# A change to a kernel

A Trainium2 kernel in raw Bass. Each change is traced through the code before it is run; then its result is given, and at the end why.

## The inputs

From the reference program:

~~~python
kernel_name = 'mk_metaformer_d2_conv_nhwc96_4aa879'
~~~

The reference program's inputs, by name, type and shape:

~~~text
x: float32 [16, 64, 64, 96]
L0_conv_W1: float32 [384, 96]
L0_conv_b1: float32 [384]
L0_conv_W2: float32 [96, 384]
L0_conv_b2: float32 [96]
L0_conv_coef: float32 [384, 3]
L0_ffn_W1: float32 [384, 96]
L0_ffn_b1: float32 [384]
L0_ffn_W2: float32 [96, 384]
L0_ffn_b2: float32 [96]
L1_conv_W_in: float32 [384, 96]
L1_conv_conv_w: float32 [192, 3]
L1_conv_conv_b: float32 [192]
L1_conv_W_x: float32 [38, 192]
L1_conv_W_dt: float32 [192, 6]
L1_conv_b_dt: float32 [192]
L1_conv_A_log: float32 [192, 16]
L1_conv_D: float32 [192]
L1_conv_W_out: float32 [96, 192]
L1_ffn_W1: float32 [384, 96]
L1_ffn_b1: float32 [384]
L1_ffn_W2: float32 [96, 384]
L1_ffn_b2: float32 [96]
~~~

## The kernel

This version passes the check below. Parts that the changes do not touch are left out, as marked.

~~~python
from contextlib import ExitStack
import concourse.bass as bass
from concourse import mybir
F32 = mybir.dt.float32
F16 = mybir.dt.float16
BF16 = mybir.dt.bfloat16
E5M2 = mybir.dt.float8e5
ACT = mybir.ActivationFunctionType
ALU = mybir.AluOpType
AX_X = mybir.AxisListType.X
SIDE = 64
C = 96
# ... lines 13 to 15 left out
BANK = 512
GRID = 100
class Chain:
    def __init__(self, eng, sem):
        self.eng, self.sem, self.base, self.n = eng, sem, 0, 0
# ... lines 21 to 39 left out
def conv_layer(nc, x, x_out, w, consts):
# ... lines 41 to 44 left out
    GROUPS = GRID // GC
# ... lines 46 to 49 left out
    ROWS = SIDE // PIECES
# ... lines 51 to 55 left out
    with ExitStack() as ctx:
        def sb(name, shape, dt=F32):
            return ctx.enter_context(nc.sbuf_tensor("conv_" + name, shape, dt))
        def sem(name):
            return ctx.enter_context(nc.semaphore("conv_" + name))
        ps = ctx.enter_context(nc.psum_tensor("conv_ps", [128, 8, BANK], F32))
# ... lines 62 to 99 left out
        normed_ready = sem("normed_ready")
# ... lines 101 to 147 left out
        def _(dve):
# ... lines 149 to 166 left out
            def rows_of(p):
                return slice(p * ROWS, (p + 1) * ROWS)
            def centre(b, p):
                rows = rows_of(p)
# ... lines 171 to 177 left out
            def variance(b, p):
                rows = rows_of(p)
                dve.wait_ge(squared, b * PIECES + p + 1)
                v.tensor_reduce(var_sums[:, rows], squares[:, rows, :], AX_X, ALU.add).then_inc(varied, 1)
            def scale(b, p):
                rows = rows_of(p)
# ... lines 184 to 241 left out
        def _(act):
            s_ = nc.scalar
            for k in (1, 2, 3, 4, 6):
                act.sem_inc(emptied[k], 1)
            def square_of(b, p):
                rows = slice(p * ROWS, (p + 1) * ROWS)
                act.wait_ge(centred, b * PIECES + p + 1)
                s_.activation(squares[:, rows, :], normed[:, rows, :], ACT.Square).then_inc(squared, 1)
            def root_of(b, p):
                rows = slice(p * ROWS, (p + 1) * ROWS)
                act.wait_ge(varied, b * PIECES + p + 1)
                s_.activation(stds[:, rows], var_sums[:, rows], ACT.Sqrt, bias=eps[:, 0:1],
                              scale=1.0 / C).then_inc(rooted, 1)
# ... lines 255 to 262 left out
            def pair(b, q, first=False):
# ... lines 264 to 311 left out
        def _(pe):
# ... lines 313 to 334 left out
            def mix(b, q, odd):
                pe.wait_ge(emptied[4], nth(b, 4, q * 2 + odd) + 2)
                pe.wait_ge(emptied[5 + odd], nth(b, 5 + odd, q) + 1)
                for i in range(GC):
                    at = ps[0:GRID, 5 + odd, i * C:(i + 1) * C]
# ... lines 340 to 344 left out
            with pe.Fori(0, images) as b:
# ... lines 346 to 364 left out
                last = GROUPS // 2 - 1
# ... lines 366 to 386 left out
def quantized_mlp(nc, name, x, x_out, w, ident_dram):
# ... lines 388 to 390 left out
    GROUPS = tokens // GROUP
    EPS = 1e-5
    U = 8
# ... lines 394 to 397 left out
    with ExitStack() as ctx:
        def sb(label, shape, dt=F32):
            return ctx.enter_context(nc.sbuf_tensor(f"{name}_{label}", shape, dt))
        def sem(label):
            return ctx.enter_context(nc.semaphore(f"{name}_{label}"))
        ps = ctx.enter_context(nc.psum_tensor(f"{name}_ps", [128, 8, BANK], F32))
# ... lines 404 to 425 left out
        ident = sb("ident", [128, 128])
        eps = sb("eps", [128, 1])
        weights_loaded = sem("weights_loaded")
        weights_ready = sem("weights_ready")
# ... lines 430 to 433 left out
        normed_ready = sem("normed_ready")
# ... lines 435 to 442 left out
        result_ready = sem("result_ready")
# ... lines 444 to 456 left out
        def _(sp):
# ... lines 458 to 477 left out
            last = GROUPS - U
# ... lines 479 to 489 left out
        def _(dve):
# ... lines 491 to 496 left out
            v.tensor_copy(w2_q[:], w2_f[:], saturate=False).then_inc(weights_ready, 1)
# ... lines 498 to 500 left out
            v.tensor_copy(b2_q[:], b2_8[:]).then_inc(weights_ready, 1)
# ... lines 502 to 512 left out
            def normalize(q, k):
                g, s = q * U + k, k % U
                dve.wait_ge(stds_ready, g + 1)
                own.done(v.reciprocal(rstds[:], stds[:, s % 2, :]))
                for i in range(PER):
                    ins = v.tensor_scalar(normed[:, s % 2, i, :], tok[:, s, i, :], moments[:, s % 2, i, 0:1],
                                          rstds[:, i:i + 1], ALU.subtract, ALU.mult)
                    own.mark(ins) if i < PER - 1 else ins.then_inc(normed_ready, 1)
# ... lines 521 to 543 left out
        def _(act):
            s_ = nc.scalar
            def root(q, k):
                g, s = q * U + k, k % U
                act.wait_ge(moments_ready, g + 1)
                s_.activation(stds[:, s % 2, :], moments[:, s % 2, :, 1], ACT.Sqrt, bias=eps[:, 0:1]).then_inc(stds_ready, 1)
            def to_h16(q, k, j):
# ... lines 551 to 554 left out
                s_.copy(h_16[:, k % 2, j, :], ps[:, H_BANK + j, :]).then_inc(h16_ready, 1)
            def quantize(q, k):
                s = k % U
                s_.activation(x_q[:, s % 2, :], ps[0:C, T_BANK + s % 2, :], ACT.Copy, saturate=False).then_inc(xq_ready, 1)
# ... lines 559 to 582 left out
        def _(pool):
            def add(q, k):
                g, s = q * U + k, k % U
                pool.wait_ge(o16_ready, g + 1 + SEED)
                pool.wait_ge(result_ready, g + 1)
                nc.gpsimd.tensor_tensor(y_16[:, s % 2, :, :], o_16[:, s % 2, :, :],
                                        b2_q[:].unsqueeze(1).to_broadcast([128, PER, C]), ALU.add).then_inc(y16_ready, 1)
                pool.wait_ge(y16_ready, g + 1 + SEED)
                nc.gpsimd.tensor_tensor(tok[:, s, :, :], tok[:, s, :, :], y_16[:, s % 2, :, :],
                                        ALU.add).then_inc(result_ready, 1)
            pool.sem_inc(result_ready, SEED)
            pool.sem_inc(y16_ready, SEED)
            pool.wait_ge(weights_ready, 3)
# ... lines 596 to 599 left out
        def _(pe):
            t = nc.tensor
            def transpose(q, k):
                s = k % U
                for i in range(PER):
                    ins = t.transpose(ps[0:C, T_BANK + s % 2, i * 128:(i + 1) * 128], normed[:, s % 2, i, :], ident[:])
                ins.then_inc(transposed, 1)
            def first(q, k):
# ... lines 608 to 619 left out
            pe.wait_ge(weights_ready, 3)
            pe.wait_ge(normed_ready, 1)
            transpose(0, 0)
            def step(q, k, g):
                at = q * U + k
                if has(g, 0):
                    pe.wait_ge(xq_ready, at + 1)
                    if g != 0:
                        pe.wait_ge(h16_ready, at * HB)
                if has(g, 2):
                    pe.wait_ge(hq_ready, at - 1 + SEED)
                if has(g, -1):
                    pe.wait_ge(normed_ready, at + 2)
                    transpose(q, k + 1)
                if has(g, 0):
                    first(q, k)
                if has(g, 2):
                    if g is not None and g >= GROUPS:
# ... lines 638 to 644 stand in the diff
    CHUNKS = TOKENS // T
    PER = T // 128
    D = 192
    JB = D // 64
    N = 16
    R = 6
    TAPS = 3
    HALO = TAPS - 1
    EPS = 1e-6
# ... lines 654 to 661 stand in the diff
    out_c = x_out.rearrange("b h w c -> (b h w) c").rearrange("(g p i) c -> g p i c", p=128, i=PER)
    with ExitStack() as ctx:
        def sb(label, shape, dt=F32):
            return ctx.enter_context(nc.sbuf_tensor(f"mamba_{label}", shape, dt))
        def sem(label):
            return ctx.enter_context(nc.semaphore(f"mamba_{label}"))
        ps = ctx.enter_context(nc.psum_tensor("mamba_ps", [128, 8, BANK], F32))
        B_BANK, DECAY_BANK, BANK_7 = 3, 4, 7
# ... lines 670 to 679 left out
        u_t = sb("u_t", [C, 2, HALO + T])
        u_tail = sb("u_tail", [C, 2, 2, HALO])
        raw = sb("raw", [128, 2, JB, T])
# ... lines 683 to 711 stand in the diff
        w_dt = sb("w_dt", [4 * N + 2 * R, JB, 128])
        b_dt = sb("b_dt", [128, JB])
# ... lines 714 to 721 left out
        weights_ready = sem("weights_ready")
# ... lines 723 to 731 left out
        normed_ready = sem("normed_ready")
# ... lines 733 to 736 left out
        raw_read = sem("raw_read")
        xc_ready = sem("xc_ready")
# ... lines 739 to 764 stand in the diff
        projected = sem("projected")
        result_ready = sem("result_ready")
        settled = sem("settled")
        loads = []
        for b in range(2):
            on = slice(64 * b, 64 * b + 64)
            wx = w["w_x_t"].rearrange("(j k) o -> k j o", k=64)
            loads += [(w_x[on, :, 16 * b:16 * b + N], wx[:, :, R:R + N]),
# ... lines 773 to 777 left out
                      (a_log[on, :, :], w["a_log"].rearrange("(j k) n -> k j n", k=64)),
                      (conv_b[on, :], w["conv_b"].rearrange("(j k) -> k j", k=64)),
# ... lines 780 to 787 stand in the diff
            return (n % CHUNKS + CHUNKS - 1) // CHUNKS
        def over_chunks(eng, body, tail=1):
            body(0, True, False)
            with eng.Fori(1, COUNT - tail) as n:
                body(n, False, False)
            for n in range(COUNT - tail, COUNT):
# ... lines 794 to 796 left out
        def wait_past(eng, sem, value):
            if not isinstance(value, int) or value > 0:
                eng.wait_ge(sem, value)
        def settle(eng):
            eng.sem_inc(settled, 1)
        def spread_of(m, b, what):
            return spread[:, bass.ds(m % 2, 1), b, what, :, :].rearrange("p s j t -> p (s j) t")
        @block.sync
        def _(sp):
# ... lines 806 to 814 left out
            def store(n):
                sp.wait_ge(result_ready, n * 2 + 2 + SEED)
# ... lines 817 to 831 stand in the diff
                        sp.dma_start(spread[64 * q:64 * q + 64, bass.ds(m % 2, 1), b, :, j, :]
                                     .rearrange("p s a t -> p (s a) t"),
                                     raw[64 * b:64 * b + 64, :, j, :]).then_inc(spread_loaded, 16)
# ... lines 835 to 862 stand in the diff
                        sp.wait_ge(tokens_loaded, (n + SLOTS - 1) * 32)
                        load(n + SLOTS - 1)
            over_chunks(sp, body, 3)
            store(COUNT - 1)
            sp.wait_ge(stored, 32 * COUNT)
        @block.vector
        def _(dve):
# ... lines 870 to 872 left out
            v.memset(carry[:, 0, :, :], 0.0).then_inc(cleared, 1)
            v.memset(u_tail[:, 0, :, :], 0.0).then_inc(cleared, 1)
            v.memset(u_t[:, :, T:T + HALO], 0.0).then_inc(cleared, 1)
# ... lines 876 to 882 stand in the diff
                v.tensor_tensor(w_taps[:, k, :], w_in[:, 0:D], conv_w[:, k, :], ALU.mult).then_inc(weights_ready, 1)
            dve.wait_ge(a_ready, 1)
            for q in range(2):
# ... lines 886 to 892 stand in the diff
                dve.wait_ge(tokens_loaded, (m + 1) * 32)
# ... lines 894 to 901 left out
            def inflow_of(n, i):
                u = n * N + i
# ... lines 904 to 922 stand in the diff
                v.tensor_tensor(gated[:], ps[:, 0:JB, :], slot(gate, n, 2).rearrange("p s j t -> p (s j) t"),
                                ALU.mult).then_inc(gated_ready, 1)
            def to_result(n, half):
                dve.wait_ge(projected, n * 2 + half + 1)
                out = slot(tok, n, SLOTS)[:, :, :, 2 * half:2 * half + 2, :].rearrange("p s b i c -> p (s b) i c")
# ... lines 928 to 934 stand in the diff
                for i in range(N):
                    if i < N - 1:
# ... lines 937 to 950 stand in the diff
            for half in range(2):
                to_result(COUNT - 1, half)
        @block.scalar
        def _(act):
# ... lines 955 to 961 stand in the diff
                act.wait_ge(log_var_ready, m + 1)
                s_.activation(guess[:], log_var[:], ACT.Exp, scale=-0.5).then_inc(guess_ready, 1)
            def normalize(m):
                act.wait_ge(rstds_ready, m + 1)
                wait_past(act, transposed, m * 2)
                settle(act)
                tokens = slot(tok, m, SLOTS).rearrange("p s b i c -> p (s b i) c")
                for i in range(2 * PER):
                    ins = s_.activation(normed[:].rearrange("p b i c -> p (b i) c")[:, i, :], tokens[:, i, :],
                                        ACT.Identity, bias=shift[:, i:i + 1], scale=rstds[:, i:i + 1])
                ins.then_inc(normed_ready, 1)
            def to_u(m, b):
                act.wait_ge(transposed, m * 2 + b + 1)
                if b == 0:
                    s_.copy(u_tail[:, 1, :, :], u_t[:, :, T:T + HALO]).then_inc(tail_saved, 1)
                    act.wait_ge(tail_saved, m + 1)
                    s_.copy(u_t[:, :, 0:HALO], u_tail[:, bass.ds(fresh(m), 1), :, :].rearrange("c s b h -> c (s b) h"))
                s_.copy(u_t[:, b, HALO:HALO + T].rearrange("c (p i) -> c i p", i=PER),
                        ps[0:C, BANK_7, :].rearrange("c (i p) -> c i p", i=PER)).then_inc(u_ready[b], 1)
            def to_raw(m, at):
                act.wait_ge(raw_summed, m * 2 * JB + at + 1)
                k = IN_ORDER[at]
                bias = conv_b[:, k:k + 1] if k < JB else 0.0
# ... lines 985 to 990 stand in the diff
                nc.scalar.preload_act_table_set("natural_log_exp_and_others")
# ... lines 992 to 1015 stand in the diff
                    act.wait_ge(spread_loaded, (n + 1) * REPS * 16)
                for j in range(JB):
                    if j != 1:
                        wait_past(act, state_ready, (u - 1) * JB + max(2, j + 1))
                        settle(act)
# ... lines 1021 to 1024 left out
            guess_root(0)
            normalize(0)
            to_u(0, 0)
            to_u(0, 1)
            for k in range(2 * JB):
# ... lines 1030 to 1066 stand in the diff
            g_ = nc.gpsimd
            g_.memset(ones[:], 1.0).then_inc(newton_ready, 1)
            pool.wait_ge(newton_ready, 1)
            def variances(m):
                pool.wait_ge(moments_ready, m + 1)
                settle(pool)
                g_.tensor_scalar(var_eps[:], moments[:, :, 1], 1.0, EPS, ALU.mult, ALU.add).then_inc(var_ready, 1)
            def refine(m):
                pool.wait_ge(guess_ready, m + 1)
                steps = m * 5 + 1
                g_.tensor_tensor(newton[:], guess[:], guess[:], ALU.mult).then_inc(newton_ready, 1)
                pool.wait_ge(newton_ready, steps + 1)
                g_.tensor_tensor(newton[:], newton[:], var_eps[:], ALU.mult).then_inc(newton_ready, 1)
                pool.wait_ge(newton_ready, steps + 2)
                settle(pool)
                g_.tensor_scalar(newton[:], newton[:], 0.5, -1.5, ALU.mult, ALU.add).then_inc(newton_ready, 1)
                pool.wait_ge(newton_ready, steps + 3)
                g_.tensor_tensor(newton[:], newton[:], guess[:], ALU.mult).then_inc(newton_ready, 1)
                pool.wait_ge(newton_ready, steps + 4)
# ... lines 1086 to 1163 stand in the diff
                    ins = t.transpose(ps[0:C, BANK_7, i * 128:(i + 1) * 128], normed[:, b, i, :], ident[:])
                ins.then_inc(transposed, 1)
            def project_in(m, at):
                k = IN_ORDER[at]
                if at == 0:
                    pe.wait_ge(u_ready[0], m + 1)
                    pe.wait_ge(u_ready[1], m + 1)
                else:
                    pe.wait_ge(raw_read, m * 2 * JB + at)
                j = k % JB
                for b in range(2):
                    rows = slice(64 * b, 64 * b + 64)
                    if k < JB:
                        for tap in range(TAPS):
                            ins = t.matmul(ps[rows, BANK_7, :], w_taps[:, tap, j * 64:(j + 1) * 64],
                                           u_t[:, b, tap:tap + T], start=tap == 0, stop=tap == TAPS - 1)
                    else:
# ... lines 1181 to 1191 stand in the diff
                ins.then_inc(dbc_summed, 1)
            def project_v(m, j):
                if j == 0:
                    pe.wait_ge(dbc_ready, m + 1)
                else:
# ... lines 1197 to 1222 stand in the diff
                    for j in range(JB):
                        ins = t.matmul(ps[:, BANK_7, i * 2 * C:(i + 1) * 2 * C],
                                       gated[:, j, :].rearrange("d (p i) -> d i p", i=PER)[:, 2 * half + i, :],
                                       w_out[:, j, :], start=j == 0, stop=j == JB - 1)
                ins.then_inc(projected, 1)
            for b in range(2):
# ... lines 1229 to 1277 stand in the diff
            project_out(COUNT - 1, 1)
def kernel(**inputs):
    import numpy as np
# ... lines 1281 to 1284 left out
    def given(name, a):
        a = np.ascontiguousarray(a)
        arrays["in_" + name] = a
        return nc.dram_tensor("in_" + name, a.shape, mybir.dt.from_np(a.dtype), kind="ExternalInput").ap()
# ... lines 1289 to 1300 left out
    def mlp(layer):
        a = {k: np.asarray(inputs[f"L{layer}_ffn_{k}"]) for k in ("W1", "b1", "W2", "b2")}
        return {"w1_t": given(f"mlp{layer}_w1_t", a["W1"].T), "b1": given(f"mlp{layer}_b1", a["b1"]),
                "w2_t": given(f"mlp{layer}_w2_t", a["W2"].T), "b2": given(f"mlp{layer}_b2", a["b2"])}
    mlps = mlp(0), mlp(1)
    names = {"w_in_t": "W_in", "conv_w_t": "conv_w", "w_x_t": "W_x", "w_dt_t": "W_dt", "w_out_t": "W_out",
             "conv_b": "conv_b", "b_dt": "b_dt", "a_log": "A_log", "d": "D"}
    mamba = {}
# ... lines 1309 to 1325 stand in the diff
~~~

## The check

Each version is built for the chip and then run in the instruction-level simulator with its race detector on. The run must end, and the outputs must be finite and agree with the reference within bounds. A version can fail by a data race, a semaphore race, a deadlock, NaN or inf, wrong values, a read of memory that it has not written, or a refusal by the build. The simulator fills memory that was never written with NaN and refuses most reads of bytes that still belong to an earlier tile.

## Change 1, to the kernel above

~~~diff
--- before.py
+++ after.py
@@ -638,7 +638,7 @@
                         pe.wait_ge(o16_ready, g - 3 + SEED)
                     second(q, k - 2)
             over_steps(pe, step)
-def mamba_layer(nc, x, x_out, w, ident_dram, select_dram, c_rows):
+def mamba_layer(nc, x, x_out, w, ident_dram, bc_rows):
     images = x.shape[0]
     PAIRS = images // 2
     T = BANK
@@ -654,8 +654,9 @@
     COUNT = PAIRS * CHUNKS
     SLOTS = 4
     IN_ORDER = (0, 3, 1, 4, 2, 5)
-    PARTS = 4
+    STATES = 8
     C_SLOTS = 4
+    DVE_J = 2
     REPS = 4 * JB
     SEED = 2
     x_c = x.rearrange("b h w c -> (b h w) c").rearrange("(g p i) c -> g p i c", p=128, i=PER)
@@ -683,29 +684,23 @@
         xc = sb("xc", [128, JB, T])
         gate = sb("gate", [128, 2, JB, T])
         dbc = sb("dbc", [4 * N + 2 * R, T])
-        rest = sb("rest", [2 * N, T])
-        mid = sb("mid", [2 * N, T], BF16)
-        b_parts = sb("b_parts", [6 * N, 2, T], BF16)
         pos = raw[:, 0, :, :]
         e = raw[:, 1, :, :]
         logs = sb("logs", [128, JB, T])
         back = sb("back", [128, JB, T])
         spread = sb("spread", [128, 2, 2, 2, JB, T])
         inflow = sb("inflow", [128, 2, JB, T])
-        state = sb("state", [128, 2, JB, T])
-        select_f = state[0:6 * N, :, :, :].rearrange("p a j t -> p (a j t)")[:, 0:N * 128].rearrange(
-            "p (n k) -> p n k", n=N)
+        state = sb("state", [128, STATES, JB, T])
+        conv_w = state[0:C, 0, :, :].rearrange("p j t -> p (j t)")[:, 0:TAPS * D].rearrange("p (k d) -> p k d", k=TAPS)
+        b_all = sb("b_all", [128, C_SLOTS, T])
         c_all = sb("c_all", [128, C_SLOTS, T])
-        part = sb("part", [128, PARTS, JB, T])
         gated = sb("gated", [128, JB, T])
         carry = sb("carry", [128, 2, N, JB])
         ones = sb("ones", [128, JB])
         ident = sb("ident", [128, 128])
         fold = sb("fold", [128, 64])
         d_diag = sb("d_diag", [128, JB, 128])
-        select = sb("select", [6 * N, N, 128], BF16)
         w_in = sb("w_in", [C, 2 * D])
-        conv_w = sb("conv_w", [C, TAPS, D])
         w_taps = sb("w_taps", [C, TAPS, D])
         conv_b = sb("conv_b", [128, JB])
         w_x = sb("w_x", [128, JB, 4 * N + 2 * R])
@@ -739,26 +734,25 @@
         gate_ready = sem("gate_ready")
         dbc_summed = sem("dbc_summed")
         dbc_ready = sem("dbc_ready")
-        hi_ready = sem("hi_ready")
-        rest_ready = sem("rest_ready")
-        mid_ready = sem("mid_ready")
-        parts_ready = sem("parts_ready")
-        low_ready = sem("low_ready")
-        c_stored = sem("c_stored")
+        bc_stored = sem("bc_stored")
+        b_loaded = [sem(f"b{s}_loaded") for s in range(C_SLOTS)]
         c_loaded = [sem(f"c{s}_loaded") for s in range(C_SLOTS)]
         v_summed = sem("v_summed")
         v_read = sem("v_read")
         e_ready = sem("e_ready")
-        log_ready = sem("log_ready")
-        back_ready = sem("back_ready")
-        sum_ready = sem("sum_ready")
+        one_ready = sem("one_ready")
+        terms_ready = sem("terms_ready")
+        delta_summed = sem("delta_summed")
         delta_ready = sem("delta_ready")
         dx_ready = sem("dx_ready")
         spread_loaded = sem("spread_loaded")
-        b_broadcast = sem("b_broadcast")
+        b_copied = sem("b_copied")
+        skipped = sem("skipped")
         decay_ready = sem("decay_ready")
         inflow_ready = sem("inflow_ready")
+        inflow_2_ready = sem("inflow_2_ready")
         state_ready = sem("state_ready")
+        carry_saved = sem("carry_saved")
         part_ready = sem("part_ready")
         part_summed = sem("part_summed")
         gated_ready = sem("gated_ready")
@@ -780,8 +774,8 @@
                       (b_dt[on, :], w["b_dt"].rearrange("(j k) -> k j", k=64)),
                       (d_skip[on, :], w["d"].rearrange("(j k) -> k j", k=64)),
                       (fold[on, :], ident_dram[0:64, 0:64])]
-        loads += [(w_in[:], w["w_in_t"]), (ident[:], ident_dram), (select_f, select_dram),
-                  (conv_w[:], w["conv_w_t"].partition_broadcast(C))]
+        loads += [(w_in[:], w["w_in_t"]), (ident[:], ident_dram),
+                  (conv_w, w["conv_w_t"].partition_broadcast(C))]
         LOADED = 16 * len(loads)
         block = ctx.enter_context(nc.Block())
         def fresh(n):
@@ -817,15 +811,20 @@
                 for b in range(2):
                     sp.dma_start(out_c[address(n, b)].rearrange("g p i c -> p g i c"),
                                  slot(tok, n, SLOTS)[:, :, b, :, :]).then_inc(stored, 16)
-            def store_c(m):
+            def store_bc(m):
                 sp.wait_ge(dbc_ready, m + 1)
-                sp.dma_start(c_rows[bass.ds(m % 2, 1)].rearrange("s r t -> (s r) t"), dbc[2 * N:4 * N, :]
-                             ).then_inc(c_stored, 16)
+                sp.dma_start(bc_rows[bass.ds(m % 2, 1)].rearrange("s r t -> (s r) t"), dbc[0:4 * N, :]
+                             ).then_inc(bc_stored, 16)
+            def rows_of(m, i, first):
+                at = first + (i % 2) * N + i // 2 * 2
+                rows = bc_rows[bass.ds(m % 2, 1), at:at + 2, :]
+                return rows.rearrange("s q t -> (s q) t").unsqueeze(1).to_broadcast([2, 64, T])
+            def load_b(m, i):
+                sp.dma_start(b_all[:, i % C_SLOTS, :], rows_of(m, i, 0)).then_inc(b_loaded[i % C_SLOTS], 16)
             def load_c(m, i):
-                rows = c_rows[bass.ds(m % 2, 1), (i % 2) * N + i // 2 * 2:(i % 2) * N + i // 2 * 2 + 2, :]
-                rows = rows.rearrange("s q t -> (s q) t").unsqueeze(1).to_broadcast([2, 64, T])
-                sp.dma_start(c_all[:, i % C_SLOTS, :], rows).then_inc(c_loaded[i % C_SLOTS], 16)
+                sp.dma_start(c_all[:, i % C_SLOTS, :], rows_of(m, i, 2 * N)).then_inc(c_loaded[i % C_SLOTS], 16)
             def spread_out(m, j):
+                sp.wait_ge(delta_ready, m * JB + j + 1)
                 sp.wait_ge(dx_ready, m * JB + j + 1)
                 for b in range(2):
                     for q in range(2):
@@ -835,28 +834,36 @@
             for n in range(SLOTS):
                 load(n)
                 sp.wait_ge(tokens_loaded, (n + 1) * 32)
-            store_c(0)
-            sp.wait_ge(c_stored, 16)
+            store_bc(0)
+            sp.wait_ge(bc_stored, 16)
             for i in range(C_SLOTS):
+                load_b(0, i)
                 load_c(0, i)
             for j in range(JB):
                 spread_out(0, j)
+            sp.wait_ge(b_copied, 1)
+            sp.wait_ge(inflow_2_ready, 1)
+            load_b(0, C_SLOTS)
             def body(n, first, last):
                 for i in range(N):
+                    if i == 7 and not last:
+                        store_bc(n + 1)
+                    if i == N - C_SLOTS - 1 and not last:
+                        sp.wait_ge(bc_stored, (n + 2) * 16)
+                        settle(sp)
                     if i < N - C_SLOTS or not last:
-                        if i == N - C_SLOTS:
-                            sp.wait_ge(c_stored, (n + 2) * 16)
-                            settle(sp)
                         sp.wait_ge(part_ready, n * N + i + 1)
                         if i < N - C_SLOTS:
                             load_c(n, i + C_SLOTS)
                         else:
                             load_c(n + 1, i + C_SLOTS - N)
-                    if i == 8 and not last:
-                        store_c(n + 1)
-                    if i in (10, 11, 12) and not last:
-                        spread_out(n + 1, i - 10)
-                    if i == 13 and not first:
+                    if i < N - C_SLOTS - 1:
+                        load_b(n, i + C_SLOTS + 1)
+                    elif not last:
+                        load_b(n + 1, i + C_SLOTS + 1 - N)
+                    if i in (11, 12, 13) and not last:
+                        spread_out(n + 1, i - 11)
+                    if i == 14 and not first:
                         store(n - 1)
                     if i == 15 and not first and not (isinstance(n, int) and n + SLOTS - 1 >= COUNT):
                         sp.wait_ge(stored, n * 32)
@@ -876,7 +883,6 @@
             v.memset(w_out[:], 0.0).then_inc(cleared, 1)
             dve.sem_inc(result_ready, SEED)
             dve.wait_ge(weights_loaded, LOADED)
-            v.tensor_copy(select[:], select_f).then_inc(weights_ready, 1)
             for j in range(JB):
                 v.tensor_scalar(d_diag[:, j, :], ident[:], d_skip[:, j:j + 1], None, ALU.mult).then_inc(weights_ready, 1)
             for k in range(TAPS):
@@ -886,7 +892,7 @@
                 on = slice(64 * q, 64 * q + 64)
                 v.tensor_scalar(a_neg[on, :, :], a_exp[on, :, :].rearrange("p j (h q) -> p q j h", q=2)[:, q],
                                 -1.0, None, ALU.mult).then_inc(weights_ready, 1)
-            dve.wait_ge(weights_ready, 1)
+            dve.wait_ge(weights_ready, 2 + JB + TAPS)
             def tokens_of(m):
                 return slot(tok, m, SLOTS).rearrange("p s b i c -> p (s b i) c")
             def statistics(m):
@@ -904,19 +910,25 @@
                 if i == 0:
                     dve.wait_ge(spread_loaded, (n + 1) * REPS * 16)
                 wait_past(dve, state_ready, (u - 1) * JB)
-                dve.wait_ge(b_broadcast, u + 1)
-                v.tensor_tensor(inflow[:, i % 2, :, :], spread_of(n, i % 2, 1),
-                                ps[:, B_BANK, :].unsqueeze(1).to_broadcast([128, JB, T]),
+                dve.wait_ge(b_copied, u + 1)
+                v.tensor_tensor(inflow[:, i % 2, 0:DVE_J, :], spread_of(n, i % 2, 1)[:, 0:DVE_J, :],
+                                ps[:, B_BANK, :].unsqueeze(1).to_broadcast([128, DVE_J, T]),
                                 ALU.mult).then_inc(inflow_ready, 1)
             def scan(n, i):
                 u = n * N + i
-                wait_past(dve, part_ready, u - 1)
+                wait_past(dve, part_summed, (u - STATES) // 2 + 1 if isinstance(u, int)
+                          else n * (N // 2) + (i - STATES) // 2 + 1)
                 dve.wait_ge(decay_ready, u + 1)
                 dve.wait_ge(inflow_ready, u + 1)
                 for j in range(JB):
+                    if j == DVE_J:
+                        dve.wait_ge(inflow_2_ready, u + 1)
                     start = carry[:, bass.ds(fresh(n), 1), i, j:j + 1].rearrange("p a b -> p (a b)")
-                    v.tensor_tensor_scan(state[:, i % 2, j, :], ps[:, DECAY_BANK + j, :], inflow[:, i % 2, j, :],
+                    v.tensor_tensor_scan(state[:, i % STATES, j, :], ps[:, DECAY_BANK + j, :], inflow[:, i % 2, j, :],
                                          start, ALU.mult, ALU.add).then_inc(state_ready, 1)
+            def to_dx(m, j):
+                dve.wait_ge(delta_ready, m * JB + j + 1)
+                v.tensor_tensor(raw[:, 1, j, :], ps[:, BANK_7, :], xc[:, j, :], ALU.mult).then_inc(dx_ready, 1)
             def to_gated(n):
                 dve.wait_ge(gate_ready, n + 1)
                 dve.wait_ge(part_summed, (n + 1) * (N // 2))
@@ -928,7 +940,8 @@
                 v.tensor_tensor(out, out, ps[:, BANK_7, 0:4 * C].rearrange("p (i b c) -> p b i c", i=2, b=2),
                                 ALU.add).then_inc(result_ready, 1)
             statistics(0)
-            dve.wait_ge(normed_ready, 1)
+            for j in range(JB):
+                to_dx(0, j)
             statistics(1)
             inflow_of(0, 0)
             def body(n, first, last):
@@ -937,14 +950,19 @@
                         inflow_of(n, i + 1)
                     elif not last:
                         inflow_of(n + 1, 0)
-                    if i == 2 and not first:
+                    if i == 3 and not first:
                         to_gated(n - 1)
                     scan(n, i)
-                    if i == 3 and not (isinstance(n, int) and n + 2 >= COUNT):
+                    if i == 8 and not (isinstance(n, int) and n + 2 >= COUNT):
                         statistics(n + 2)
-                    if i == 7 and not first:
+                    if i == 11 and not last:
+                        to_dx(n + 1, 0)
+                    if i == 12 and not last:
+                        to_dx(n + 1, 1)
+                        to_dx(n + 1, 2)
+                    if i == 13 and not first:
                         to_result(n - 1, 0)
-                    if i == 12 and not first:
+                    if i == 14 and not first:
                         to_result(n - 1, 1)
             over_chunks(dve, body, 2)
             to_gated(COUNT - 1)
@@ -955,7 +973,7 @@
             s_ = nc.scalar
             act.wait_ge(weights_loaded, LOADED)
             s_.activation(a_exp[:], a_log[:], ACT.Exp).then_inc(a_ready, 1)
-            act.wait_ge(weights_ready, 3 + JB + TAPS)
+            act.wait_ge(weights_ready, 2 + JB + TAPS)
             def guess_root(m):
                 act.wait_ge(var_ready, m + 1)
                 s_.activation(log_var[:], var_eps[:], ACT.Ln).then_inc(log_var_ready, 1)
@@ -985,6 +1003,7 @@
                 s_.activation(raw[:, k // JB, k % JB, :], ps[:, BANK_7, :], ACT.Identity, bias=bias).then_inc(raw_read, 1)
             def silus(m):
                 act.wait_ge(raw_read, (m + 1) * 2 * JB)
+                wait_past(act, skipped, m)
                 s_.activation(xc[:], raw[:, 0, :, :], ACT.Silu).then_inc(xc_ready, 1)
                 s_.activation(slot(gate, m, 2).rearrange("p s j t -> p (s j) t"), raw[:, 1, :, :], ACT.Silu
                               ).then_inc(gate_ready, 1)
@@ -992,24 +1011,30 @@
             def to_dbc(m):
                 act.wait_ge(dbc_summed, m + 1)
                 s_.copy(dbc[:], ps[0:4 * N + 2 * R, BANK_7, :]).then_inc(dbc_ready, 1)
-                act.wait_ge(dbc_ready, m + 1)
-                s_.copy(b_parts[0:2 * N, bass.ds(m % 2, 1), :].rearrange("p s t -> p (s t)"), dbc[0:2 * N, :]
-                        ).then_inc(hi_ready, 1)
-            def to_mid(m):
-                act.wait_ge(rest_ready, m + 1)
-                s_.copy(mid[:], rest[:]).then_inc(mid_ready, 1)
-                s_.copy(b_parts[2 * N:4 * N, bass.ds(m % 2, 1), :].rearrange("p s t -> p (s t)"), rest[:]
-                        ).then_inc(parts_ready, 1)
-            def softplus(m, j):
+            def to_v(m, j):
                 if j == 0:
                     act.wait_ge(gate_ready, m + 1)
                 act.wait_ge(v_summed, m * JB + j + 1)
                 s_.activation(pos[:, j, :], ps[:, BANK_7, :], ACT.Relu, bias=b_dt[:, j:j + 1])
                 s_.activation(logs[:, j, :], ps[:, BANK_7, :], ACT.Abs, bias=b_dt[:, j:j + 1]).then_inc(v_read, 1)
-                act.wait_ge(v_read, m * JB + j + 1)
-                s_.activation(e[:, j, :], logs[:, j, :], ACT.Exp, scale=-1.0).then_inc(e_ready, 1)
-                act.wait_ge(e_ready, m * JB + j + 1)
-                s_.activation(logs[:, j, :], e[:, j, :], ACT.Ln, bias=1.0).then_inc(log_ready, 1)
+            def to_e(m):
+                act.wait_ge(v_read, (m + 1) * JB)
+                s_.activation(e, logs[:], ACT.Exp, scale=-1.0).then_inc(e_ready, 1)
+            def to_log(m):
+                act.wait_ge(e_ready, m + 1)
+                s_.activation(logs[:], e, ACT.Ln, bias=1.0)
+                s_.activation(back[:], e, ACT.Identity, bias=1.0).then_inc(one_ready, 1)
+            def to_back(m):
+                act.wait_ge(one_ready, m + 1)
+                s_.activation(back[:], back[:], ACT.Identity, bias=1.0, scale=-1.0).then_inc(terms_ready, 1)
+            def to_delta(m, j):
+                act.wait_ge(delta_summed, m * JB + j + 1)
+                s_.copy(pos[:, j, :], ps[:, BANK_7, :]).then_inc(delta_ready, 1)
+            def copy_b(n, i):
+                u = n * N + i
+                act.wait_ge(b_loaded[i % C_SLOTS], (n * (N // C_SLOTS) + i // C_SLOTS + 1) * 16)
+                wait_past(act, inflow_ready, u)
+                s_.copy(ps[:, B_BANK, :], b_all[:, i % C_SLOTS, :]).then_inc(b_copied, 1)
             def decay_of(n, i):
                 u = n * N + i
                 if i == 0:
@@ -1030,37 +1055,59 @@
                 to_raw(0, k)
             silus(0)
             to_dbc(0)
-            to_mid(0)
             for j in range(JB):
-                softplus(0, j)
+                to_v(0, j)
+            to_e(0)
+            to_log(0)
+            to_back(0)
+            for j in range(JB):
+                to_delta(0, j)
             guess_root(1)
             normalize(1)
+            copy_b(0, 0)
             decay_of(0, 0)
+            copy_b(0, 1)
             def body(n, first, last):
                 more = not (isinstance(n, int) and n + 2 >= COUNT)
                 for i in range(N):
+                    if i < N - 2:
+                        copy_b(n, i + 2)
+                    elif not last:
+                        copy_b(n + 1, i + 2 - N)
+                    if not last:
+                        if i == 0:
+                            to_u(n + 1, 0)
+                            to_u(n + 1, 1)
+                        if i in (1, 2, 3):
+                            to_raw(n + 1, 2 * i - 2)
+                            to_raw(n + 1, 2 * i - 1)
+                        if i == 5:
+                            silus(n + 1)
+                        if i == 6:
+                            to_dbc(n + 1)
+                        if i == 7:
+                            to_v(n + 1, 0)
+                            to_v(n + 1, 1)
+                        if i == 8:
+                            to_v(n + 1, 2)
+                            to_e(n + 1)
+                        if i == 9:
+                            to_log(n + 1)
+                        if i == 10:
+                            to_back(n + 1)
+                        if i == 11:
+                            to_delta(n + 1, 0)
+                            to_delta(n + 1, 1)
+                        if i == 12:
+                            to_delta(n + 1, 2)
+                    if i == 13 and more:
+                        guess_root(n + 2)
+                    if i == 14 and more:
+                        normalize(n + 2)
                     if i < N - 1:
                         decay_of(n, i + 1)
                     elif not last:
                         decay_of(n + 1, 0)
-                    if not last:
-                        if i == 0:
-                            to_u(n + 1, 0)
-                            to_u(n + 1, 1)
-                        if 1 <= i < 1 + 2 * JB:
-                            to_raw(n + 1, i - 1)
-                        if i == 6:
-                            silus(n + 1)
-                        if i == 8:
-                            to_dbc(n + 1)
-                        if i in (9, 10, 11):
-                            softplus(n + 1, i - 9)
-                        if i == 9:
-                            to_mid(n + 1)
-                    if i == 5 and more:
-                        guess_root(n + 2)
-                    if i == 7 and more:
-                        normalize(n + 2)
             over_chunks(act, body, 2)
         @block.gpsimd
         def _(pool):
@@ -1086,78 +1133,54 @@
                 settle(pool)
                 g_.tensor_scalar(rstds[:], newton[:], -1.0, 0.0, ALU.mult, ALU.add).then_inc(newton_ready, 1)
                 g_.tensor_tensor(shift[:], moments[:, :, 0], newton[:], ALU.mult).then_inc(rstds_ready, 1)
-            def to_rest(m):
-                pool.wait_ge(hi_ready, m + 1)
-                g_.tensor_tensor(rest[:], dbc[0:2 * N, :],
-                                 b_parts[0:2 * N, bass.ds(m % 2, 1), :].rearrange("p s t -> p (s t)"),
-                                 ALU.subtract).then_inc(rest_ready, 1)
-            def to_low(m):
-                pool.wait_ge(mid_ready, m + 1)
-                g_.tensor_tensor(b_parts[4 * N:6 * N, bass.ds(m % 2, 1), :].rearrange("p s t -> p (s t)"),
-                                 rest[:], mid[:], ALU.subtract).then_inc(low_ready, 1)
-                pool.wait_ge(low_ready, m + 1)
-            def to_delta(m, j):
-                k = m * JB + j
-                pool.wait_ge(e_ready, k + 1)
+            def inflow_of(n, i):
+                u = n * N + i
+                if i == 0:
+                    pool.wait_ge(spread_loaded, (n + 1) * REPS * 16)
+                pool.wait_ge(b_loaded[i % C_SLOTS], (n * (N // C_SLOTS) + i // C_SLOTS + 1) * 16)
                 settle(pool)
-                g_.tensor_scalar(back[:, j, :], e[:, j, :], 1.0, 1.0, ALU.mult, ALU.add).then_inc(back_ready, 1)
-                pool.wait_ge(log_ready, k + 1)
-                g_.tensor_tensor(pos[:, j, :], pos[:, j, :], logs[:, j, :], ALU.add).then_inc(sum_ready, 1)
-                pool.wait_ge(back_ready, 3 * k + 1)
-                settle(pool)
-                g_.tensor_scalar(back[:, j, :], back[:, j, :], 1.0, -1.0, ALU.mult, ALU.add).then_inc(back_ready, 1)
-                pool.wait_ge(back_ready, 3 * k + 2)
-                g_.tensor_tensor(back[:, j, :], e[:, j, :], back[:, j, :], ALU.subtract).then_inc(back_ready, 1)
-                pool.wait_ge(back_ready, 3 * k + 3)
-                pool.wait_ge(sum_ready, k + 1)
-                g_.tensor_tensor(pos[:, j, :], pos[:, j, :], back[:, j, :], ALU.add).then_inc(delta_ready, 1)
-                pool.wait_ge(delta_ready, k + 1)
-                if j == 0:
-                    pool.wait_ge(xc_ready, m + 1)
-                g_.tensor_tensor(e[:, j, :], pos[:, j, :], xc[:, j, :], ALU.mult).then_inc(dx_ready, 1)
+                g_.tensor_tensor(inflow[:, i % 2, DVE_J:JB, :].rearrange("p j t -> p (j t)"),
+                                 spread_of(n, i % 2, 1)[:, DVE_J, :], b_all[:, i % C_SLOTS, :],
+                                 ALU.mult).then_inc(inflow_2_ready, 1)
             variances(0)
             refine(0)
             variances(1)
-            to_rest(0)
-            to_low(0)
-            for j in range(JB):
-                to_delta(0, j)
             refine(1)
+            inflow_of(0, 0)
+            inflow_of(0, 1)
             def body(n, first, last):
                 more = not (isinstance(n, int) and n + 2 >= COUNT)
                 for i in range(N):
                     u = n * N + i
                     pool.wait_ge(state_ready, (u + 1) * JB)
-                    g_.tensor_tensor(carry[:, 1, i, :], state[:, i % 2, :, T - 1], ones[:], ALU.mult)
-                    wait_past(pool, part_summed, n * (N // 2) + i // 2 - 1)
+                    g_.tensor_tensor(carry[:, 1, i, :], state[:, i % STATES, :, T - 1], ones[:],
+                                     ALU.mult).then_inc(carry_saved, 1)
+                    pool.wait_ge(carry_saved, u + 1)
+                    settle(pool)
                     pool.wait_ge(c_loaded[i % C_SLOTS], (n * (N // C_SLOTS) + i // C_SLOTS + 1) * 16)
-                    g_.tensor_tensor(part[:, i % PARTS, :, :], state[:, i % 2, :, :],
+                    g_.tensor_tensor(state[:, i % STATES, :, :], state[:, i % STATES, :, :],
                                      c_all[:, i % C_SLOTS, :].unsqueeze(1).to_broadcast([128, JB, T]),
                                      ALU.mult).then_inc(part_ready, 1)
-                    if i == 4 and more:
+                    if i < N - 2:
+                        inflow_of(n, i + 2)
+                    elif not last:
+                        inflow_of(n + 1, i + 2 - N)
+                    if i == 9 and more:
                         variances(n + 2)
-                    if i == 6 and more:
+                    if i == 13 and more:
                         refine(n + 2)
-                    if not last:
-                        if i == 8:
-                            to_rest(n + 1)
-                        if i == 9:
-                            pool.wait_ge(part_ready, u + 1)
-                            to_low(n + 1)
-                        if i in (9, 10, 11):
-                            to_delta(n + 1, i - 9)
             over_chunks(pool, body, 2)
         @block.tensor
         def _(pe):
             t = nc.tensor
-            pe.wait_ge(weights_ready, 3 + JB + TAPS)
+            pe.wait_ge(weights_ready, 2 + JB + TAPS)
             def transpose(m, b):
                 if b == 0:
                     pe.wait_ge(normed_ready, m + 1)
                     if not (isinstance(m, int) and m <= 1):
                         pe.wait_ge(result_ready, m * 2 - 2)
-                    if not (isinstance(m, int) and m == 0):
-                        pe.wait_ge(v_read, m * JB)
+                    wait_past(pe, delta_ready, m * JB)
+                    wait_past(pe, dx_ready, m * JB)
                 else:
                     pe.wait_ge(u_ready[0], m + 1)
                 for i in range(PER):
@@ -1181,11 +1204,9 @@
                         ins = t.matmul(ps[rows, BANK_7, :], w_in[:, D + j * 64:D + (j + 1) * 64],
                                        u_t[:, b, HALO:HALO + T], start=True, stop=True)
                 ins.then_inc(raw_summed, 1)
-            def project_dbc(m, after_result):
+            def project_dbc(m):
                 pe.wait_ge(xc_ready, m + 1)
                 pe.wait_ge(raw_read, (m + 1) * 2 * JB)
-                if after_result:
-                    pe.wait_ge(result_ready, m * 2 - 1)
                 for j in range(JB):
                     ins = t.matmul(ps[0:4 * N + 2 * R, BANK_7, :], w_x[:, j, :], xc[:, j, :],
                                    start=j == 0, stop=j == JB - 1)
@@ -1197,26 +1218,28 @@
                     pe.wait_ge(v_read, m * JB + j)
                 t.matmul(ps[:, BANK_7, :], w_dt[4 * N:4 * N + 2 * R, j, :], dbc[4 * N:4 * N + 2 * R, :],
                          start=True, stop=True).then_inc(v_summed, 1)
-            def spread_b(n, i):
-                u = n * N + i
-                if i == 0:
-                    pe.wait_ge(parts_ready, n + 1)
-                    pe.wait_ge(low_ready, n + 1)
-                wait_past(pe, inflow_ready, u)
-                t.matmul(ps[:, B_BANK, :], select[:, i, :],
-                         b_parts[:, bass.ds(n % 2, 1), :].rearrange("p s t -> p (s t)"),
-                         start=True, stop=True).then_inc(b_broadcast, 1)
-            def accumulate(n, pair, first):
-                if pair == 0 and not first:
-                    pe.wait_ge(gated_ready, n)
+            def sum_delta(m, j):
+                if j == 0:
+                    pe.wait_ge(terms_ready, m + 1)
+                    pe.wait_ge(v_read, (m + 1) * JB)
+                else:
+                    pe.wait_ge(delta_ready, m * JB + j)
+                    pe.wait_ge(dx_ready, m * JB + j)
+                for at, term in enumerate((pos, logs, e, back)):
+                    ins = t.matmul(ps[:, BANK_7, :], ident[:], term[:, j, :], start=at == 0, stop=at == 3)
+                ins.then_inc(delta_summed, 1)
+            def skip(n):
+                wait_past(pe, gated_ready, n)
+                for j in range(JB):
+                    ins = t.matmul(ps[:, j, :], d_diag[:, j, :], xc[:, j, :], start=True, stop=False)
+                ins.then_inc(skipped, 1)
+            def accumulate(n, pair):
                 pe.wait_ge(part_ready, n * N + pair * 2 + 2)
                 for j in range(JB):
                     for b in range(2):
-                        ins = t.matmul(ps[64 * b:64 * b + 64, j, :], fold[:], part[:, (pair * 2 + b) % PARTS, j, :],
-                                       start=pair == 0, stop=pair == N // 2 - 1)
+                        ins = t.matmul(ps[64 * b:64 * b + 64, j, :], fold[:], state[:, (pair * 2 + b) % STATES, j, :],
+                                       start=False, stop=pair == N // 2 - 1)
                 ins.then_inc(part_summed, 1)
-            def skip(n, j):
-                t.matmul(ps[:, j, :], d_diag[:, j, :], xc[:, j, :], start=False, stop=False)
             def project_out(n, half):
                 pe.wait_ge(gated_ready, n + 1)
                 for i in range(2):
@@ -1229,49 +1252,51 @@
                 transpose(0, b)
             for k in range(2 * JB):
                 project_in(0, k)
-            project_dbc(0, False)
+            project_dbc(0)
             for j in range(JB):
                 project_v(0, j)
-            spread_b(0, 0)
+            for j in range(JB):
+                sum_delta(0, j)
             def body(n, first, last):
                 for i in range(N):
-                    if i < N - 1:
-                        spread_b(n, i + 1)
-                    elif not last:
-                        spread_b(n + 1, 0)
+                    if i == 4:
+                        skip(n)
                     if i % 2 == 0 and i >= 4:
-                        accumulate(n, i // 2 - 2, first)
+                        accumulate(n, i // 2 - 2)
                     elif i % 2 == 0 and not first:
-                        accumulate(n - 1, N // 2 - 2 + i // 2, False)
-                    if i == 4:
-                        skip(n, 0)
-                        skip(n, 1)
-                    if i == 6:
-                        skip(n, 2)
-                    if i == 0 and not last:
-                        transpose(n + 1, 0)
-                        transpose(n + 1, 1)
-                    if 1 <= i < 1 + 2 * JB and not last:
-                        project_in(n + 1, i - 1)
-                    if i == 7 and not first:
+                        accumulate(n - 1, N // 2 - 2 + i // 2)
+                    if not last:
+                        if i == 0:
+                            transpose(n + 1, 0)
+                            transpose(n + 1, 1)
+                        if i in (1, 2, 3):
+                            project_in(n + 1, 2 * i - 2)
+                            project_in(n + 1, 2 * i - 1)
+                        if i == 6:
+                            project_dbc(n + 1)
+                        if i == 7:
+                            project_v(n + 1, 0)
+                            project_v(n + 1, 1)
+                        if i == 8:
+                            project_v(n + 1, 2)
+                        if i == 11:
+                            sum_delta(n + 1, 0)
+                        if i == 12:
+                            sum_delta(n + 1, 1)
+                            sum_delta(n + 1, 2)
+                    if i == 13 and not first:
                         if last:
                             pe.wait_ge(result_ready, n * 2)
                         else:
-                            pe.wait_ge(raw_read, (n + 2) * 2 * JB)
+                            pe.wait_ge(delta_ready, (n + 2) * JB)
+                            pe.wait_ge(dx_ready, (n + 2) * JB)
                         project_out(n - 1, 0)
-                    if i == 8 and not last:
-                        project_dbc(n + 1, not first)
-                    if i in (9, 10, 11) and not last:
-                        project_v(n + 1, i - 9)
-                    if i == 12 and not first:
-                        if last:
-                            pe.wait_ge(result_ready, n * 2 + 1)
-                        else:
-                            pe.wait_ge(v_read, (n + 2) * JB)
+                    if i == 14 and not first:
+                        pe.wait_ge(result_ready, n * 2 + 1)
                         project_out(n - 1, 1)
             over_chunks(pe, body)
-            accumulate(COUNT - 1, N // 2 - 2, False)
-            accumulate(COUNT - 1, N // 2 - 1, False)
+            accumulate(COUNT - 1, N // 2 - 2)
+            accumulate(COUNT - 1, N // 2 - 1)
             pe.wait_ge(result_ready, COUNT * 2)
             project_out(COUNT - 1, 0)
             pe.wait_ge(result_ready, COUNT * 2 + 1)
@@ -1309,17 +1334,12 @@
     for key, name in names.items():
         a = np.asarray(inputs["L1_conv_" + name])
         mamba[key] = given("mamba_" + key, a.T if key.endswith("_t") and key != "b_dt" else a)
-    select = np.zeros((3, 2, 16, 8, 2, 2, 64), np.float32)
-    for b in range(2):
-        for n in range(16):
-            select[:, b, n, n // 2, b, n % 2, :] = 1.0
-    select = given("select", select.reshape(96, 16, 128))
     ident = given("ident", np.eye(128, dtype=np.float32))
     mid = [nc.dram_tensor(f"x{i}", tuple(x.shape), F32, kind="Internal").ap() for i in (1, 2, 3)]
-    c_rows = nc.dram_tensor("c_rows", (2, 32, BANK), F32, kind="Internal").ap()
+    bc_rows = nc.dram_tensor("bc_rows", (2, 64, BANK), F32, kind="Internal").ap()
     out = nc.dram_tensor("out", tuple(x.shape), F32, kind="ExternalOutput").ap()
     conv_layer(nc, x, mid[0], conv, consts)
     quantized_mlp(nc, "mlp0", mid[0], mid[1], mlps[0], ident)
-    mamba_layer(nc, mid[1], mid[2], mamba, ident, select, c_rows)
+    mamba_layer(nc, mid[1], mid[2], mamba, ident, bc_rows)
     quantized_mlp(nc, "mlp1", mid[2], out, mlps[1], ident)
     return run_bass_kernel_spmd(nc, [arrays], core_ids=[0]).results[0]["out"]
~~~

### Trace

1. Hunks in order.
 - Signature and final call: `select_dram` goes; `c_rows` becomes `bc_rows`, shape (2, 64, BANK).
 - Constants: `PARTS` goes; `STATES = 8`, `DVE_J = 2`.
 - Buffers: `rest`, `mid`, `b_parts`, `part`, `select` go; `state` has 8 slots; `conv_w` is a view of state slot 0; `b_all` is new.
 - Semaphores: ten removed, twelve added (`b_loaded` is four).
 - SP: stores B and C rows, loads both as broadcasts, spread_out at 11 to 13.
 - DVE: inflow for j 0 and 1, scan into 8 slots, `to_dx` from BANK_7.
 - ACT: `copy_b` writes bank 3; softplus split into stages.
 - Pool: inflow for j=2, in-place C multiply, `carry_saved`.
 - PE: `sum_delta` on bank 7, `skip` opens banks 0 to 2, `spread_b` goes.

2. Space, per partition. `state` grows from 12288 to 49152 and `b_all` adds 8192: +45056. Removed: part 24576, select 4096, conv_w 2304, rest 2048, b_parts 2048, mid 1024 = 36096. Net +8960. Printed buffers: raw 12288, gate 12288, spread 49152, inflow 12288, state 49152, b_all and c_all 16384, xc, logs, back, gated 24576, u_t 4112, dbc 2048, weights and small items about 9000. With tok (4·2·4·96·4 = 12288) and normed 3072 inferred from their indexing, the sum is near 207,900 of about 212,800 (the Trainium skill gives about 208 KiB usable). Unprinted items are small statistics and `a_log` tables, about 1 KiB. It fits, though not by much.

3. `conv_w` in `state[0:C, 0]`: 576 of 1536 columns, loaded by DMA before `weights_loaded`. Can a scan overwrite it while w_taps reads it? DVE increments `weights_ready` 3 (d_diag) + 3 (taps) + 2 (a_neg) = 8, and `dve.wait_ge(weights_ready, 2 + JB + TAPS)` is 8. ACT and PE wait for the same 8. Closed.

4. B layout. Old `select` mapped step i=(n//2)*2+b to row b*16+n, partition half n%2. `rows_of` takes `(i % 2) * N + i // 2 * 2` and the next row, each over 64 partitions: same mapping, fp32 instead of three bf16 parts. `store_bc` writes `dbc[0:4 * N]`, so C starts at 2N, as `load_c` passes. Values agree.

5. `b_all` reuse. At SP step i, `load_b(n, i+5)` overwrites slot (i+1)%4, whose readers are `copy_b(i+1)` on ACT and `inflow_of(i+1)` on Pool. SP has waited only `part_ready` u+1. Is that enough? Part i waits for scan i; DVE issues `inflow_of(n, i+1)` before `scan(n, i)`, and it waits `b_copied` u+2, so the ACT copy is done. Pool issued inflow i+1 in step i-1, before part i; the Trainium skill's GPSIMD page makes each Q7 serve its queue in order, with completion needing all eight, so part i complete implies it. Prologue: slot 0 is reloaded after `b_copied` 1 and `inflow_2_ready` 1. At i=15, `load_b(n+1,4)` replaces (n+1,0), read by Pool at step 14 and covered by DVE's inflow before scan 15. Counts: slot 0 reaches 16 for i=0, 32 for i=4; `n*4 + i//4 + 1` matches.

6. DRAM rows. `load_b(n+1,0)` is issued at i=11, after `bc_stored` (n+2)*16 waited in that same step; `load_c(n+1,0)` follows at 12. Slot m%2 is rewritten two chunks later, after its loads were consumed. `dbc` is rewritten by to_dbc(n+1) on ACT step 6, after `copy_b(n,0)`, whose load followed `bc_stored` for n. Closed.

7. Bank 3. ACT writes fp32 to PSUM, legal. `copy_b(u)` waits `inflow_ready` u, i.e. DVE's read of u-1; DVE waits `b_copied` u+1. No overlap. DVE reads one PSUM input plus SBUF; Pool's j=2 part uses SBUF only, both operands [128, 512].

8. Inflow halves. Pool writes inflow slot i%2 for i+2 after `state_ready` (u+1)*3, so scan i is done. DVE waits `(u - 1) * JB`, scan u-2. Scan waits `inflow_2_ready` u+1 at j=2.

9. State slots. Scan u=8 waits part_summed 1, u=9 also 1, u=10 waits 2; u=0 gives -3 and is skipped. Symbolic i=7 gives 8n+0, pair 7 of the previous chunk. Is this reached? PE issues pair p at step 2p+4, so scan i needs PE step i-4. The Pool multiply in place follows `carry_saved` u+1, and PE waits `part_ready`. Carry for scan(n+1,i) was written 16 steps earlier, before part u-8. Closed.

10. Banks 0 to 2. `skip(n)` waits `gated_ready` n, then start=True over all 128 partitions and 512 columns; accumulates follow with start=False on the same queue, bits set, so they add. For xc, silus(n+1) waits `skipped` n+1; the gate slot is protected too, since skip waited for to_gated(n-1).

11. Softplus. Sum is relu(v) + ln(1+e) + e + (1-(1+e)): the earlier compensated form. logs is read by to_e and overwritten by to_log after `e_ready`. `terms_ready` comes last on in-order ACT. `to_delta` overwrites pos[j] after `delta_summed`; `to_dx` overwrites e[j] and reads bank 7 after `delta_ready`, so ACT and DVE never share the bank. `sum_delta(j+1)` waits both.

12. raw against the spread DMAs: the twelve DMAs wait delta and dx; ACT's decay_of(n,0) waits `spread_loaded` before to_raw(n+1). Spread slot reuse follows part_ready at step 11.

13. Deadlock, steps 11 and 12. DVE 11: inflow 12, scan 11, to_dx(0). ACT 11: copy_b(13) needs inflow 12; to_delta(0) needs PE 11; to_delta(1) needs PE 12, which needs dx 0 and parts through 9. decay 12 then issues. DVE 12: inflow 13, scan 12, to_dx(1), to_dx(2); ACT 12: copy_b(14), then to_delta(2), which needs dx 1. No cycle.

14. Steps 13 to 14. guess_root(n+2) needs Pool variances at 9, after statistics at DVE 8. normalize at ACT 14 needs refine at Pool 13, which needs scan 13; decay 13 and 14 and copy_b 15 are already issued. Pool 14 waits for spread n+1, sent by SP 13 after part 13. PE 14 waits `result_ready` 2n+1: 2 seed + 2(n-1) + 1, to_result(n-1,0) at DVE 13. SP 7 waits to_dbc (ACT 6), whose B rows were loaded by SP 3. PE 0 waits results 2n, delivered in body n-1. Tail: `COUNT*2` and `COUNT*2+1` match.

15. moments: the removed `dve.wait_ge(normed_ready, 1)` protected statistics(1) against refine(0). Now to_dx(0) waits `delta_ready`, which ACT issues after normalize(0) waited `rstds_ready`. Closed. The bodies of `slot`, the end of `over_chunks` and `statistics` are left out.

16. No fault is found. The riskiest access is `load_b(n, i+5)` with no direct wait on its two readers; it is closed by DVE's `dve.wait_ge(b_copied, u + 1)` before the preceding scan and by Pool order ahead of `part_ready`. The remaining doubt is the space margin and unseen lines. The forecast is a pass.

Verdict before the run: it passes the check (chance of passing: 80 in 100).

### Result

The version passed the check. It also gave the right result on a Trainium2 chip.

## Why change 1 passed

A near version failed with a data race:

~~~text
PsumBankConflict: PSUM bank conflict (core 0): Activation READ(mamba_ps) and the earlier DVE READ(mamba_ps) both use PSUM bank 7, partitions 0-31, and nothing orders them: the earlier instruction is DVE instruction #3414 and engine Activation is only synchronized with DVE instructions through #3413.
Prior Instruction I-4572 : DVE TensorTensor wait:S[mamba_delta_summed]>=1 out=[dt.float32@mamba_raw_set+1536:[[3072, 128], [1, 512]]] in=[dt.float32@mamba_ps_set+3584:[[4096, 128], [1, 512]], dt.float32@mamba_xc_set:[[1536, 128], [1, 512]]] op=AluOpType.mult  update:S[mamba_dx_ready]++1
[cut]
~~~

From that version to this one:

~~~diff
--- before.py
+++ after.py
@@ -753,4 +753,5 @@
         inflow_2_ready = sem("inflow_2_ready")
         state_ready = sem("state_ready")
+        carry_saved = sem("carry_saved")
         part_ready = sem("part_ready")
         part_summed = sem("part_summed")
@@ -927,5 +928,5 @@
                                          start, ALU.mult, ALU.add).then_inc(state_ready, 1)
             def to_dx(m, j):
-                dve.wait_ge(delta_summed, m * JB + j + 1)
+                dve.wait_ge(delta_ready, m * JB + j + 1)
                 v.tensor_tensor(raw[:, 1, j, :], ps[:, BANK_7, :], xc[:, j, :], ALU.mult).then_inc(dx_ready, 1)
             def to_gated(n):
@@ -1138,4 +1139,5 @@
                     pool.wait_ge(spread_loaded, (n + 1) * REPS * 16)
                 pool.wait_ge(b_loaded[i % C_SLOTS], (n * (N // C_SLOTS) + i // C_SLOTS + 1) * 16)
+                settle(pool)
                 g_.tensor_tensor(inflow[:, i % 2, DVE_J:JB, :].rearrange("p j t -> p (j t)"),
                                  spread_of(n, i % 2, 1)[:, DVE_J, :], b_all[:, i % C_SLOTS, :],
@@ -1152,5 +1154,8 @@
                     u = n * N + i
                     pool.wait_ge(state_ready, (u + 1) * JB)
-                    g_.tensor_tensor(carry[:, 1, i, :], state[:, i % STATES, :, T - 1], ones[:], ALU.mult)
+                    g_.tensor_tensor(carry[:, 1, i, :], state[:, i % STATES, :, T - 1], ones[:],
+                                     ALU.mult).then_inc(carry_saved, 1)
+                    pool.wait_ge(carry_saved, u + 1)
+                    settle(pool)
                     pool.wait_ge(c_loaded[i % C_SLOTS], (n * (N // C_SLOTS) + i // C_SLOTS + 1) * 16)
                     g_.tensor_tensor(state[:, i % STATES, :, :], state[:, i % STATES, :, :],
~~~

The riskiest spot is BANK_7 after `sum_delta`. ACT's `s_.copy(pos[:, j, :], ps[:, BANK_7, :])` and DVE's `v.tensor_tensor(raw[:, 1, j, :], ps[:, BANK_7, :], xc[:, j, :], ALU.mult)` both read the same PE result.

In the near version both waited on `delta_summed`, so PE's matmul released both and nothing ordered the two reads. The message shows this. I-4572 waits `S[mamba_delta_summed]>=1`, reads `mamba_ps_set+3584` (7 × 512, bank 7) and writes `mamba_raw_set+1536`, which is `to_dx(0, 0)`. The Activation partner is cut off; it is likely `to_delta(0, 0)`.

The rule comes from the message, and the Trainium skill's PSUM page agrees: a ScalarE read and a VectorE read of one bank and quadrant collide, although neither writes.

This version waits `dve.wait_ge(delta_ready, m * JB + j + 1)`, raised by the ACT copy itself, so DVE reads only after ACT has finished. In the other direction, `sum_delta` for j > 0 waits `pe.wait_ge(dx_ready, m * JB + j)`, so the next ACT copy cannot start before DVE's read ends. PE also waits on `dx_ready` in `transpose` and, except in the last chunk, before `project_out(n - 1, 0)`. The simulator pass and the correct result on the chip are separate observations.

The trace in hindsight. Step 11 decided it: `to_dx` "reads bank 7 after delta_ready, so ACT and DVE never share the bank", which holds through `dx_ready` for later j.

Three slips change nothing. Step 2 gives "near 207,900"; its listed items make 182,288, and with its 9000 and 15,360 come to 206,648. Its "about 1 KiB" of unprinted items is too low: `w_out`, whose line is left out, has `JB` blocks of `2 * C` columns and so takes 2304 bytes in F32, which makes 208,952 before the remaining small items, still under about 212,800. Step 9 says "scan i needs PE step i-4"; that holds for even i, while for odd i it is i-5 (u=9 needs pair 0, step 4).

Step 16 ranks `load_b` riskiest, a place that no shown run broke. Steps 2 and 15 lean on left-out lines: small buffers, `slot`, the end of `over_chunks`, `statistics`. The build settles the space doubt.

To carry over. When a change lets ScalarE and VectorE both read one PSUM result, check that one engine waits on the other's completion and not merely on the matmul's, since two reads of the same bank and quadrant also collide.
